# A change to a kernel

A Trainium2 kernel in raw Bass. Each change is traced through the code before it is run; then its result is given, and at the end why.

## The inputs

The reference program's inputs, by name, type and shape:

~~~text
x: float32 [1, 256, 512]
ctx_2048: float32 [1, 4096, 512]
L0_xattn_wq: float32 [512, 2048]
L0_xattn_wk: float32 [512, 512]
L0_xattn_wv: float32 [512, 512]
L0_xattn_wo: float32 [2048, 512]
L0_xattn_wk_ctx: float32 [512, 512]
L0_xattn_wv_ctx: float32 [512, 512]
L0_xattn_q_norm_w: float32 [128]
L0_xattn_k_norm_w: float32 [128]
L0_attn_W_in: float32 [2320, 512]
L0_attn_conv_w: float32 [1280, 4]
L0_attn_conv_b: float32 [1280]
L0_attn_dt_bias: float32 [16]
L0_attn_A_log: float32 [16]
L0_attn_D: float32 [16]
L0_attn_norm_weight: float32 [1024]
L0_attn_W_out: float32 [512, 1024]
L0_ffn_gate_w: float32 [512, 32]
L0_ffn_wg: float32 [32, 512, 192]
L0_ffn_wu: float32 [32, 512, 192]
L0_ffn_wd: float32 [32, 192, 512]
L0_ffn_sg: float32 [512, 384]
L0_ffn_su: float32 [512, 384]
L0_ffn_sd: float32 [384, 512]
~~~

## The kernel

This version passes the check below. Parts that the changes do not touch are left out, as marked.

~~~python
import numpy as np
import concourse.bass as bass
from concourse import mybir
F32 = mybir.dt.float32
F32R = mybir.dt.float32r
ALU = mybir.AluOpType
ACT = mybir.ActivationFunctionType
AX = mybir.AxisListType.X
P = 128
L, DM = 256, 512
TT = L // P
KD = DM // P
TC = 4096
NT = TC // P
NH, NKV, HD = 16, 4, 128
H2 = HD // 2
REP = NH // NKV
TK = TC + L
KTILES = TK // P
NPAIR = KTILES // 2
CH = 512
NCHK = TC // CH + 1
SCALE = 1.0 / float(np.sqrt(HD))
BATCH = 256
NBATCH = TC // BATCH
BT = BATCH // P
NCR = 3
PIECE = 1024
NPIECE = -(-TK // PIECE)
MASKED = -3.0e38
# ... lines 31 to 33 left out
NPT = 4
NEXP = 4
EXP_STEP = 1024
# ... lines 37 to 46 left out
NE, FE, TOPK, FS = 32, 192, 6, 384
NFS = FS // P
NFT = NFS + NE * FE // P
# ... lines 50 to 56 left out
class Region:
    def __init__(self, nc, base, size):
        self.nc, self.base, self.size, self.used = nc, base, size, 0
    def take(self, name, shape, dtype=F32, parts=P):
        n = 4 * int(np.prod(shape))
        n = (n + 31) // 32 * 32
        assert self.used + n <= self.size, (name, self.used, n, self.size)
        t = self.nc.alloc_sbuf_tensor_at(name, [parts, *shape], dtype, offset=self.base + self.used)
        self.used += n
        return t
    def again(self):
        return Region(self.nc, self.base, self.size)
class Port:
    def __init__(self, e):
        self.e = e
        self.seen = {}
    def wait_ge(self, sem, value):
        if self.seen.get(sem.name, 0) < value:
            self.seen[sem.name] = value
            self.e.wait_ge(sem, value)
class Plan:
    def __init__(self):
# ... lines 79 to 83 left out
        self.parts, self.part_number = [], {}
# ... lines 85 to 94 left out
        for qt in range(2):
            for c in LATE_CHUNKS:
                self.third.append(self.add(0, qt, c))
        waiting = [(0, qt, i) for i in range(NEXP) for qt in range(2)]
# ... lines 99 to 103 left out
        for h in range(NH):
            todo = (ahead if h == 0 else [(qt, c) for qt in range(2) for c in range(NCHK)]) if h + 1 < NH else []
            for kk in range(NPAIR):
                self.parts_in_step[h, kk] = [self.part(*waiting.pop(0)) for _ in range(EXPS_AT[kk]) if waiting]
                here = self.in_step[h, kk] = []
                for _ in range(min(SCORES_AT[kk], len(todo))):
                    qt, c = todo.pop(0)
                    here.append(self.add(h + 1, qt, c))
                    if c == NCHK - 1:
                        waiting += [(h + 1, qt, i) for i in range(NEXP)]
                if kk == SPREAD_AT:
# ... lines 115 to 122 left out
    def add(self, h, qt, c, bank=None):
        bank = self.next_bank() if bank is None else bank
        n = len(self.chunks)
        self.chunks.append((h, qt, c, bank))
        self.number[h, qt, c] = n
        self.bank_history[bank].append(("chunk", n))
        return n
    def part(self, h, qt, i):
        n = len(self.parts)
        self.parts.append((h, qt, i))
        self.part_number[h, qt, i] = n
        return n
    def before(self, bank, what):
        k = self.bank_history[bank].index(what)
        return self.bank_history[bank][k - 1] if k else None
    def last_chunk(self, h):
# ... lines 139 to 144 stand in the diff
    return ap.unsqueeze(2).to_broadcast([P, 4, n])
def build_program(nc, t):
    from contextlib import ExitStack
    ctx = ExitStack()
    with ctx:
        def sem(name):
            return ctx.enter_context(nc.semaphore(name))
        plan = Plan()
        base = (nc.sbuf_base + 31) // 32 * 32
        sizes = dict(keep=12288, k=34816, v=34816, spare=16096, s01=34816, s23=34816, pt=12288, q=32768)
        region, at = {}, base
        for name, size in sizes.items():
            region[name] = Region(nc, at, size)
            at += size
        assert at <= nc.sbuf_usable_end, (at, nc.sbuf_usable_end)
# ... lines 160 to 171 stand in the diff
        shifted = keep.take("shifted", [TT, 1])
        rstd = keep.take("rstd", [TT, 1])
        conv_w = keep.take("conv_w", [NCT, DCONV])
        conv_b = keep.take("conv_b", [NCT])
        nw = keep.take("nw", [DI // P])
        dt_bias = keep.take("dt_bias", [MH])
        a_log = keep.take("a_log", [MH])
        d_all = keep.take("d_all", [MH])
        ea = keep.take("ea", [MH])
        gate_w = keep.take("gate_w", [KD, NE])
        front = Region(nc, region["k"].base, region["k"].size + region["v"].size)
        xn = Region(nc, front.base, 4096).take("xn", [TT, DM])
# ... lines 184 to 188 left out
        xnT = front.take("xnT", [2, KD, L], F32R)
# ... lines 190 to 194 left out
        back = Region(nc, region["spare"].base, region["spare"].size + 2 * 34816 + region["pt"].size)
        w_ctx = [back.take("w_ctx_hi", [KD, 2, 512], F32R), back.take("w_ctx_lo", [KD, 2, 512], F32R)]
        ctx_raw = [back.take(f"ctx_raw{i}", [BT, KD, P]) for i in range(NCR)]
# ... lines 198 to 212 left out
        vN = Region(nc, region["v"].base, 34816).take("vN", [2, KTILES, HD], F32R)
        s_buf = [region["s01"].take(f"scores{i}", [TK]) for i in range(2)] + [region["s23"].take(f"scores{i}", [TK]) for i in range(2, 4)]
# ... lines 215 to 230 left out
        m23 = region["s23"].again()
# ... lines 232 to 236 left out
        x_pad = m23.take("x_pad", [NCT, PAD + L])
        xc = m23.take("xc", [NCT, L])
        gate = m23.take("gate", [TT, DI])
# ... lines 240 to 245 left out
        y = Region(nc, region["q"].base + 24576, 8192).take("y", [TT, DI])
        xD = Region(nc, region["v"].base + 24576, 8192).take("xD", [TT, DI])
        xds = Region(nc, region["k"].base + 5 * 6144, 4096).take("xds", [DI])
        ms = Region(nc, region["v"].base + 32768, 2048)
        conv_acc = [(ms if i < 2 else mv).take(f"conv_acc{i}", [L]) for i in range(4)]
        dtb = [keep.take(f"dt{i}", [TT, MH]) for i in range(9)]
        cs = keep.take("cs", [TT, MH])
        ecs = keep.take("ecs", [MH])
        dec0 = keep.take("dec0", [MH])
        g_m = [keep.take(f"g_m{i}", [P]) for i in range(2)]
        b_nat = keep.take("b_nat", [NS])
        junk = Region(nc, m23.base, 4096).take("junk", [DI])
        yT = Region(nc, m23.base + 4096, 8192).take("yT", [DI // P, L])
        ysum = keep.take("ysum", [TT, 1])
        yrs = keep.take("yrs", [TT, 1])
        rr = region["k"].again()
        e_raw = [rr.take(f"e_raw{i}", [3, 512]) for i in range(NRAW)]
        hq, hs = region["q"].again(), Region(nc, region["v"].base, 24576)
        fs = Region(nc, region["spare"].base, region["spare"].size)
        e_hl = [reg.take(f"e_hl{i}", [2, 3, 512], F32R) for i, reg in enumerate([hq, hq, hs, hs, fs])]
        over_xc = Region(nc, m23.base + 14464, 10240)
        fn = over_xc.take("fn", [TT, DM])
# ... lines 268 to 275 stand in the diff
        act_hl = [[fp.take(f"act{i}_{j}", [L], F32R) for j in range(2)] for i in range(3)]
        up_w = [fp.take(f"up_w{i}", [L]) for i in range(2)]
        scores_x = fs.take("scores_x", [TT, NE + 2])
        replaced = fs.take("replaced", [TT, NE + 2])
        top = fs.take("top", [TT, 8])
        cw = fs.take("cw", [TT, NE])
        csum = fs.take("csum", [TT, 1])
        crec = fs.take("crec", [TT, 1])
        cT = fs.take("cT", [L], parts=NE)
        consts = sem("consts")
        ln_stat, ln_rstd, ln_out, ln_turned = sem("ln_stat"), sem("ln_rstd"), sem("ln_out"), sem("ln_turned")
        w_ctx_in = wo_in = [sem(f"in_w_ctx_then_wo{k}") for k in range(KD)]
        first_in = [sem(f"in_first_then_e{s}") for s in range(BT)]
        ctx_in = [sem(f"in_ctx_then_e{i}") for i in range(NCR)]
# ... lines 290 to 299 stand in the diff
        ksq_done, kssq_done, krs_done, kn_done = sem("ksq"), sem("kssq"), sem("krs"), sem("kn")
        v_hi, v_lo, k_turned, ks_hi, ks_lo, k_tail = sem("v_hi"), sem("v_lo"), sem("k_turned"), sem("ks_hi"), sem("ks_lo"), sem("k_tail")
        w_hi, w_lo, xnT_hi, xnT_lo, rope_done = sem("w_hi"), sem("w_lo"), sem("xnT_hi"), sem("xnT_lo"), sem("rope_done")
        own_proj, own_sq, own_ssq, own_rs, own_nm, own_rot = (sem("own_" + n) for n in ("proj", "sq", "ssq", "rs", "nm", "rot"))
        own_turned, own_hi, own_lo, vself_hi, vself_lo = (sem("own_" + n) for n in ("turned", "hi", "lo", "vhi", "vlo"))
        scored, maxed, nmax, expd, pturned = sem("scored"), sem("maxed"), sem("nmax"), sem("expd"), sem("pturned")
        p_hi, p_lo, pv, inv, spread, rden_done = sem("p_hi"), sem("p_lo"), sem("pv"), sem("inv"), sem("spread"), sem("rden_done")
        ho, oT_hi, oT_lo = sem("ho"), sem("oT_hi"), sem("oT_lo")
        wo_hi_done, wo_lo_d, wo_lo_p, wo_done, x1 = sem("wo_hi_done"), sem("wo_lo_dve"), sem("wo_lo_pool"), sem("wo_done"), sem("x1")
        uT_done, ea_done, pads_w_out, zp, gated_z = (sem(n) for n in ("uT_done", "ea_done", "pads_w_out", "zp", "gated_z"))
        dt_mm, dtc, dt_exp, xp, xpad_done, conv, xc_done = (sem(n) for n in ("dt_mm", "dtc", "dt_exp", "xp", "xpad_done", "conv", "xc_done"))
        cs_done, gm_bt, gq, bnat_st, xt, xr = (sem(n) for n in ("cs_done", "gm_bt", "gq", "bnat_st", "xt", "xr"))
        dec_exp, drow, dsub_d, dsub_a, dec_e, dmask = (sem(n) for n in ("dec_exp", "drow", "dsub_dve", "dsub_act", "dec_e", "dmask"))
# ... lines 313 to 320 stand in the diff
            return divmod(i - FIRST_OWN, 2)
        def ctx_arrived(b):
            return ctx_in[b % NCR], 16 * (b // NCR + (1 if b % NCR else 0))
# ... lines 324 to 341 left out
        def pe_program(e):
            pe = Port(e)
            def three(dst, lhs, rhs, first=True, last=True):
                for m, (a, w) in enumerate(PRODUCTS):
                    done = e.matmul(dst, lhs(a), rhs(w), start=first and m == 0, stop=last and m == 2)
                return done
# ... lines 348 to 365 left out
            def turn(i):
# ... lines 367 to 370 left out
                for g in range(NKV):
                    done = e.transpose(bank[tb][:, g * P:(g + 1) * P], k_normed[z][:, g * HD:(g + 1) * HD], ident[:, :])
                done.then_inc(k_turned, 1)
            def own_project(n):
# ... lines 375 to 382 left out
                for k in range(KD):
                    done = three(bank[6][:, :], lambda a: xnT[:, a, k, tt * P:(tt + 1) * P], lambda w: w_hl[c % 2][:, w, k, :],
# ... lines 385 to 394 left out
                    done = e.transpose(bank[7][:, h * P:(h + 1) * P], normed[z][:, h * HD:(h + 1) * HD], ident[:, :])
                done.then_inc(own_turned, 1)
# ... lines 397 to 403 stand in the diff
                if i >= 1:
                    turn(i - 1)
# ... lines 406 to 408 left out
                if 0 <= n < NSTEP and half == 0:
                    own_project(n)
# ... lines 411 to 417 stand in the diff
                pe.wait_ge(own_lo, NSTEP - TT)
                wait_bank_after(pe, b, ("chunk", s))
                three(bank[b][:, 0:n], lambda a: qT[a][:, h, qt * P:(qt + 1) * P], lambda w: kT[:, w, lo:lo + n]).then_inc(scored, 1)
            def turn_weights(h, kk):
                n, z = h * NPAIR + kk, h % 2
# ... lines 423 to 427 left out
                elif n == 1:
                    pe.wait_ge(ks_lo, NT - 1)
# ... lines 430 to 435 stand in the diff
            def weigh(n):
                h, kk = divmod(n, NPAIR)
                g, z = h // REP, h % 2
                ring = pT[n % NPT]
                pe.wait_ge(p_lo, n + 1)
                pe.wait_ge(v_in[kk // 4], 16 * (g + 1))
                if kk == 0:
                    if h == 0:
                        pe.wait_ge(ks_lo, NT)
                    elif h == 1:
# ... lines 446 to 454 stand in the diff
                pe.wait_ge(inv, 4 * (h + 1))
                wait_bank_after(pe, b, ("spread", h))
                e.matmul(bank[b][:, 0:L], ones[:, :], diag[h % 2][:, :, :].rearrange("p a b -> p (a b)"), start=True, stop=True).then_inc(spread, 1)
# ... lines 458 to 462 left out
            for h in range(NH):
                for kk in range(NPAIR):
                    turn_weights(h, kk)
                    for s in plan.in_step[h, kk]:
                        score(s)
                    n = h * NPAIR + kk
                    if n >= LAG:
                        weigh(n - LAG)
                    if kk == SPREAD_AT:
                        spread_sums(h)
            for n in range(NH * NPAIR - LAG, NH * NPAIR):
                weigh(n)
            for tt in range(TT):
                wait_bank_after(pe, tt, None)
                for h in range(NH):
# ... lines 478 to 483 left out
                    for m, (a, w) in enumerate([(0, wo_hi), (0, wo_lo), (1, wo_hi)]):
# ... lines 485 to 487 left out
            def project_z(tt, c):
# ... lines 489 to 493 left out
                else:
                    pe.wait_ge(p_lo, NH * NPAIR)
# ... lines 496 to 630 left out
            def up(j):
                w = e_hl[j % NHL]
                pe.wait_ge(e_lo, j + 1)
                pe.wait_ge(fT_l, 4)
                if j >= 3:
                    pe.wait_ge(prod, j - 2)
# ... lines 637 to 640 left out
                for m, b in enumerate(GATE_UP[j % 3]):
                    for k in range(KD):
                        done = three(bank[b][:, 0:L], lambda a: w[:, a, m, k * P:(k + 1) * P], lambda x: fT_hl[x][:, k, :], k == 0, k == KD - 1)
                    done.then_inc(upped, 1)
            def down(j):
                w = e_hl[j % NHL]
                pe.wait_ge(act_lo, j + 1)
                if j == 0:
                    pe.wait_ge(x2, 2)
# ... lines 650 to 656 stand in the diff
                    pe.wait_ge(topk, 18)
                    pe.wait_ge(x2, 2)
                    for tt in range(TT):
                        done = e.transpose(bank[4][0:NE, tt * P:(tt + 1) * P], cw[:, tt, :], ident[:, :])
# ... lines 661 to 663 left out
            for j in range(NFT - DOWN_LAG, NFT):
                down(j)
        def dve_program(e):
# ... lines 667 to 675 left out
            def rest_of_k(i):
                slot, s, tb = (i // BT) % 2, i % BT, 4 + i % 2
                dve.wait_ge(ks_hi, i + 1)
                hi_at, lo_at = (k_stage[slot][:, :, j, s * P:(s + 1) * P] for j in range(2))
                e.scalar_tensor_tensor(out=lo_at, in0=bank[tb][:, :].rearrange("p (g t) -> p g t", g=NKV), scalar=k_w[:, 0:1], in1=hi_at,
                                       op0=ALU.mult, op1=ALU.subtract).then_inc(ks_lo, 1)
            def after(i):
                z, slot, s = i % 2, (i // BT) % 2, i % BT
# ... lines 684 to 697 left out
            def own_split(n):
# ... lines 699 to 703 left out
                hi, lo = (k_self[0][:, :, to], k_self[1][:, :, to]) if c == 0 else (qT[j][:, 4 * (c - 2):4 * (c - 1), to] for j in range(2))
                dve.wait_ge(own_hi, m + 1)
                e.tensor_tensor(lo, src, hi, ALU.subtract).then_inc(own_lo, 1)
# ... lines 707 to 731 left out
            for i in range(NT):
# ... lines 733 to 738 left out
                        dve.wait_ge(xnT_hi, tt + 1)
                        e.tensor_tensor(xnT[:, 1, :, tt * P:(tt + 1) * P], bank[6 + tt][:, :].rearrange("p (k t) -> p k t", k=KD),
                                        xnT[:, 0, :, tt * P:(tt + 1) * P], ALU.subtract).then_inc(xnT_lo, 1)
# ... lines 742 to 748 stand in the diff
                    split_w(n // TT + 1)
                if 1 <= n <= NSTEP and half == 0:
                    own_split(n - 1)
                if 0 <= n < NSTEP and half == 0:
                    own_rotate(n)
            def evict(s):
                h, qt, c, b = plan.chunks[s]
# ... lines 756 to 773 stand in the diff
                dve.wait_ge(maxed, max(plan.number[h, qt, c] for c in range(NCHK)) + 1)
                e.reduce_max(row_max[row][:, :], chunk_max[row][:, :], AX).then_inc(nmax, 1)
                dve.wait_ge(nmax, 2 * m + 1)
                e.tensor_scalar(neg_max[row][:, :], row_max[row][:, :], -SCALE, None, ALU.mult).then_inc(nmax, 1)
            def invert_sums(h):
                z = h % 2
                dve.wait_ge(expd, max(plan.part_number[h, qt, NEXP - 1] for qt in range(2)) + 1)
# ... lines 781 to 784 left out
                for qt in range(2):
                    e.tensor_scalar(diag[z][:, qt, :], ident[:, :], rden[z][:, qt, 0:1], None, ALU.mult).then_inc(inv, 1)
            def finish_head(h):
                z = h % 2
                dve.wait_ge(rden_done, h + 1)
                dve.wait_ge(pv, (h + 1) * NPAIR)
                if h >= 2:
                    dve.wait_ge(oT_lo, h - 1)
                e.tensor_tensor(head_out[z][:, :], bank[5 + z][:, 0:L], rden_all[z][:, :], ALU.mult).then_inc(ho, 1)
# ... lines 794 to 802 left out
            for qt in range(2):
# ... lines 804 to 808 left out
            for h in range(NH):
                for kk in range(NPAIR):
# ... lines 811 to 814 left out
                    tb, ring = (3, 4, 7)[n % 3], pT[n % NPT]
                    e.tensor_tensor(ring[1][:, :], bank[tb][:, :], ring[0][:, :], ALU.subtract).then_inc(p_lo, 1)
# ... lines 817 to 862 left out
            for n, lo in enumerate(PAIRS):
                dve.wait_ge(xpad_done, n + 1)
                dve.wait_ge(pads_w_out, 1)
                for j in range(DCONV):
                    for i in range(2):
                        ct, z = lo + i, 2 * (n % 2) + i
                        if j == 0:
                            if n >= 2:
                                dve.wait_ge(xc_done, 2 * (n - 2) + i + 1)
                            e.tensor_scalar(conv_acc[z][:, :], x_pad[:, ct, 0:L], conv_w[:, ct, 0:1], None, ALU.mult).then_inc(conv, 1)
# ... lines 873 to 964 left out
            def rest_of_e(j):
                src, dst = e_raw[j % NRAW], e_hl[j % NHL]
                dve.wait_ge(e_hi, j + 1)
                e.tensor_tensor(dst[:, 1], src[:, :, :], dst[:, 0], ALU.subtract).then_inc(e_lo, 1)
# ... lines 969 to 985 left out
            for tt in range(TT):
                e.max(top[:, tt, :], scores_x[:, tt, :]).then_inc(topk, 1)
            for tt in range(TT):
                dve.wait_ge(topk, 1 + tt)
                e.tensor_copy(top[:, tt, TOPK:8], scores_x[:, tt, NE:NE + 2]).then_inc(topk, 1)
            for tt in range(TT):
                dve.wait_ge(topk, 3 + tt)
                e.match_replace(replaced[:, tt, :], top[:, tt, :], scores_x[:, tt, :], -4.0).then_inc(topk, 1)
            for tt in range(TT):
                dve.wait_ge(topk, 5 + tt)
                e.tensor_scalar(replaced[:, tt, 0:NE], replaced[:, tt, 0:NE], -3.0, None, ALU.is_lt).then_inc(topk, 1)
            for tt in range(TT):
                dve.wait_ge(topk, 7 + tt)
                e.tensor_tensor(cw[:, tt, :], replaced[:, tt, 0:NE], scores_x[:, tt, 0:NE], ALU.mult).then_inc(topk, 1)
            for tt in range(TT):
                dve.wait_ge(topk, 9 + tt)
                e.reduce_sum(csum[:, tt, :], cw[:, tt, :], AX).then_inc(topk, 1)
            for tt in range(TT):
                dve.wait_ge(topk, 11 + tt)
                e.tensor_scalar(csum[:, tt, :], csum[:, tt, :], 1e-20, None, ALU.add).then_inc(topk, 1)
            for tt in range(TT):
                dve.wait_ge(topk, 13 + tt)
                e.reciprocal(crec[:, tt, :], csum[:, tt, :]).then_inc(topk, 1)
            for tt in range(TT):
                dve.wait_ge(topk, 15 + tt)
                e.tensor_scalar(cw[:, tt, :], cw[:, tt, :], crec[:, tt, :], None, ALU.mult).then_inc(topk, 1)
            def weigh_up(j):
                if j < NFS:
                    return
# ... lines 1015 to 1021 stand in the diff
                    for p0, ex in ((0, ex0), (H2, ex1)):
                        done = e.tensor_tensor(up_w[j % 2][p0:p0 + H2, :], src[p0:p0 + H2, :], comb[p0:p0 + H2, ex, :], ALU.mult)
                done.then_inc(up_weighted, 1)
            def gate_up(j):
                z = j % 2
                dve.wait_ge(silu, j + 1)
                if j >= NFS:
                    dve.wait_ge(up_weighted, j - NFS + 1)
                    up_half = up_w[z][:, :]
                else:
                    dve.wait_ge(upped, 2 * j + 2)
                    up_half = bank[GATE_UP[j % 3][1]][:, 0:L]
                e.tensor_tensor(hid[z][1][:, :], hid[z][0][:, :], up_half, ALU.mult).then_inc(prod, 1)
            def rest_of_act(j):
                dve.wait_ge(act_hi, j + 1)
                e.tensor_tensor(act_hl[j % 3][1][:, :], hid[j % 2][1][:, :], act_hl[j % 3][0][:, :], ALU.subtract).then_inc(act_lo, 1)
            rest_of_e(2)
            for j in range(NFT):
# ... lines 1040 to 1043 left out
                if j == 0:
                    dve.wait_ge(rl_ct, 3)
                    e.tensor_copy(cT[:, :], bank[4][0:NE, 0:L]).then_inc(topk, 1)
# ... lines 1047 to 1054 stand in the diff
            def split_ctx(i):
                b, s, z = i // BT, i % BT, i % 2
                if b == 0:
                    act.wait_ge(first_in[s], 16)
# ... lines 1059 to 1062 left out
                e.copy(ctx_hl[z][:, 0], ctx_raw[b % NCR][:, s]).then_inc(ctx_hi, 1)
            def main_of_k(i):
                b, s, tb = i // BT, i % BT, 4 + i % 2
                slot = b % 2
                act.wait_ge(k_turned, i + 1)
                act.wait_ge(sides_in, 64)
                if b >= 2:
                    act.wait_ge(k_out[slot], 16 * (b // 2))
                e.activation(k_stage[slot][:, :, 0, s * P:(s + 1) * P], bank[tb][:, :].rearrange("p (g t) -> p g t", g=NKV), ACT.Copy,
                             scale=k_w[:, 0:1]).then_inc(ks_hi, 1)
            def after(i):
                b, s, z = i // BT, i % BT, i % 2
                slot = b % 2
# ... lines 1076 to 1079 left out
                if b >= 2:
                    act.wait_ge(v_out[slot], 16 * (b // 2))
                elif i == 0:
                    act.wait_ge(wc_lo, KD)
                e.copy(v_stage[slot][:, :, 0, s, :], bank[2 + z][:, :].rearrange("p (g d) -> p g d", g=NKV)).then_inc(v_hi, 1)
# ... lines 1085 to 1090 left out
            def own_split(n):
# ... lines 1092 to 1098 left out
                hi = k_self[0][:, :, to] if c == 0 else qT[0][:, 4 * (c - 2):4 * (c - 1), to]
                e.copy(hi, bank[7][:, :].rearrange("p (h t) -> p h t", h=4)).then_inc(own_hi, 1)
# ... lines 1101 to 1115 left out
            for i in range(NT):
# ... lines 1117 to 1119 left out
                    for tt in range(TT):
                        act.wait_ge(ln_turned, tt + 1)
                        e.copy(xnT[:, 0, :, tt * P:(tt + 1) * P], bank[6 + tt][:, :].rearrange("p (k t) -> p k t", k=KD)).then_inc(xnT_hi, 1)
# ... lines 1123 to 1129 stand in the diff
                    split_w(n // TT + 1)
                if 1 <= n <= NSTEP and half == 0:
                    own_split(n - 1)
# ... lines 1133 to 1136 left out
            act.wait_ge(own_lo, NSTEP - TT)
            tail = TC - BATCH
            e.copy(kT[:, :, tail:TC], k_stage[(NBATCH - 1) % 2][:, 0]).then_inc(k_tail, 1)
# ... lines 1140 to 1146 stand in the diff
                e.activation(s_buf[row][:, lo:hi], s_buf[row][:, lo:hi], ACT.Exp, bias=neg_max[row][:, 0:1], scale=SCALE,
                             accum_out=sums[z][:, qt, i:i + 1]).then_inc(expd, 1)
            def finish_head(h):
# ... lines 1150 to 1152 left out
            def main_of_wo(i):
                act.wait_ge(wo_in[i // WO_HEADS], 32)
                act.wait_ge(pturned, H15 * NPAIR)
# ... lines 1156 to 1158 left out
            for h in range(NH):
                z = h % 2
                for kk in range(NPAIR):
                    n = h * NPAIR + kk
                    if h == H15 and kk >= WO_FROM:
                        main_of_wo(kk - WO_FROM)
                    tb, ring = (3, 4, 7)[n % 3], pT[n % NPT]
# ... lines 1166 to 1168 left out
                    else:
                        for slot in range(2):
                            act.wait_ge(k_out[slot], 16 * NBATCH // 2)
                            act.wait_ge(v_out[slot], 16 * NBATCH // 2)
                    e.copy(ring[0][:, :], bank[tb][:, :]).then_inc(p_hi, 1)
                    for p in plan.parts_in_step[h, kk]:
                        exponential(p)
                    if kk == LAG - 1 and h:
                        finish_head(h - 1)
                    if kk == SPREAD_AT:
                        act.wait_ge(spread, h + 1)
                        e.copy(rden_all[z][:, :], bank[plan.spread_bank[h]][:, 0:L]).then_inc(rden_done, 1)
# ... lines 1181 to 1191 left out
            e.activation(ex_, ac_, ACT.Exp, scale=-1.0).then_inc(dt_exp, 1)
# ... lines 1193 to 1197 left out
            for n, lo in enumerate(PAIRS):
                act.wait_ge(xp, n + 1)
                e.copy(x_pad[:, lo:lo + 2, PAD:], bank[n % 3][:, :].rearrange("p (c t) -> p c t", c=2)).then_inc(xpad_done, 1)
                for i in range(2):
                    act.wait_ge(conv, 8 * n + 7 + i)
                    e.activation(xc[:, lo + i, :], conv_acc[2 * (n % 2) + i][:, :], ACT.Silu, bias=conv_b[:, lo + i:lo + i + 1]).then_inc(xc_done, 1)
# ... lines 1204 to 1210 left out
            def decay_rows(tt, c):
# ... lines 1212 to 1214 left out
                e.activation(rows, rows, ACT.Exp, scale=1.0).then_inc(dec_e, 1)
# ... lines 1216 to 1222 left out
                e.activation(rows, rows, ACT.Exp, scale=-1.0).then_inc(dec_e, 1)
# ... lines 1224 to 1237 left out
            def main_of_e(j):
                act.wait_ge(e_in[j % NRAW], ctx_total[j % NRAW] + 16 * (j // NRAW + 1))
                if j >= NHL:
                    act.wait_ge(downed, j - NHL + 1)
                e.copy(e_hl[j % NHL][:, 0], e_raw[j % NRAW][:, :, :]).then_inc(e_hi, 1)
# ... lines 1243 to 1252 left out
            e.activation(scores_x[:, :, 0:NE], bank[3][:, 0:TT * NE].rearrange("p (t e) -> p t e", t=TT), ACT.Sigmoid).then_inc(sg_done, 1)
            main_of_e(2)
            def silu_of(j):
                act.wait_ge(upped, 2 * j + 1)
                if j >= 2:
                    act.wait_ge(prod, j - 1)
                e.activation(hid[j % 2][0][:, :], bank[GATE_UP[j % 3][0]][:, 0:L], ACT.Silu).then_inc(silu, 1)
            def main_of_act(j):
                act.wait_ge(prod, j + 1)
                if j >= 3:
                    act.wait_ge(downed, j - 2)
                e.copy(act_hl[j % 3][0][:, :], hid[j % 2][1][:, :]).then_inc(act_hi, 1)
            for j in range(NFT):
# ... lines 1266 to 1268 left out
                if j + 3 < NFT:
                    main_of_e(j + 3)
            main_of_act(NFT - 1)
        def pool_program(e):
            pool = Port(e)
# ... lines 1274 to 1289 stand in the diff
            def split_ctx(i):
                b, s, z = i // BT, i % BT, i % 2
                pool.wait_ge(ctx_hi, i + 1)
                e.tensor_tensor(ctx_hl[z][:, 1], ctx_raw[b % NCR][:, s], ctx_hl[z][:, 0], ALU.subtract).then_inc(ctx_lo, 1)
            def rope_tables(i):
                j = 1 - i
                w = w_norm[:, j, :]
                pool.wait_ge(sides_in, 64)
                for tt in range(TT):
                    e.tensor_tensor(rope[:, tt, j, 0, :], rope_raw[:, tt, 0, :], w, ALU.mult).then_inc(rope_done, 1)
                    for a, b in ((0, H2), (H2, 0)):
                        e.tensor_tensor(rope[:, tt, j, 1, a:a + H2], rope_raw[:, tt, 1, a:a + H2], w[:, b:b + H2], ALU.mult).then_inc(rope_done, 1)
            split_ctx(0)
            for i in range(NT):
                if i + 1 < NT:
                    split_ctx(i + 1)
                if i == 0:
                    for tt in range(TT):
                        inverse_std(tt, tt)
# ... lines 1309 to 1316 stand in the diff
                    pool.wait_ge(own_ssq, 2 * m + 2)
                    e.tensor_tensor(rs[n % 2][:, :], ssq[n % 2][:, :], power[:, 0:4], ALU.pow).then_inc(own_rs, 1)
            def finish_head(h):
# ... lines 1320 to 1325 left out
            for h in range(NH):
                for kk in range(NPAIR):
                    if h == H15 and kk >= WO_FROM:
                        rest_of_wo(kk - WO_FROM)
                    if kk == LAG - 1 and h:
                        finish_head(h - 1)
            finish_head(H15)
            for i in range(NPAIR - WO_FROM, NH):
# ... lines 1334 to 1347 left out
                e.tensor_tensor(yrs[:, tt, :], ysum[:, tt, :], power[:, 0:1], ALU.pow).then_inc(yrs_done, 1)
            inverse_std(4, 0)
            inverse_std(5, 1)
# ... lines 1351 to 1359 stand in the diff
                if b < NBATCH:
                    if b >= NCR:
                        sp.wait_ge(ctx_lo, BT * (b - NCR + 1))
                    e.dma_start(ctx_raw[b % NCR][:, :, :, :], t["ctx"][:, b * BT:(b + 1) * BT]).then_inc(ctx_in[b % NCR], 16)
            def load_w(c):
                if c < NW:
                    if c:
                        sp.wait_ge(w_lo, c)
                    e.dma_start(w_raw[:, :, :], t["w_qkv"][:, c]).then_inc(w_raw_in, 16)
            def spill(b):
                slot = b % 2
                sp.wait_ge(ks_lo, BT * (b + 1))
                e.dma_start(k_spill[:, :, :, b * BATCH:(b + 1) * BATCH].rearrange("g l p t -> p g l t"),
                            k_stage[slot][:, :, :, :].bitcast(F32)).then_inc(k_out[slot], 16)
                sp.wait_ge(v_lo, BT * (b + 1))
                e.dma_start(v_spill[:, :, :, b * BT:(b + 1) * BT, :].rearrange("g l p t d -> p g l (t d)"),
                            v_stage[slot][:, :, :, :, :].bitcast(F32).rearrange("p g l t d -> p g l (t d)")).then_inc(v_out[slot], 16)
            def spill_self():
                sp.wait_ge(own_lo, TT)
                sp.wait_ge(vself_lo, TT)
                for j in range(2):
                    e.dma_start(k_spill[:, j, :, TC:TK].rearrange("g p t -> p g t"), k_self[j][:, :, :].bitcast(F32)).then_inc(self_out, 16)
                    for tt in range(TT):
                        e.dma_start(v_spill[:, j, :, NBATCH * BT + tt, :].rearrange("g p d -> p g d"),
                                    v_self[j][:, tt, :].bitcast(F32).rearrange("p (g d) -> p g d", g=NKV)).then_inc(self_out, 16)
            def load_k(g, i, lo=None, hi=None):
                lo, hi = lo or i * PIECE, hi or min((i + 1) * PIECE, TK)
                e.dma_start(kT[:, :, lo:hi].bitcast(F32), k_spill[g][:, :, lo:hi].rearrange("l p t -> p l t")).then_inc(k_in[i], 16)
            def load_v(g, i):
                lo, hi = i * PIECE // P, min((i + 1) * PIECE, TK) // P
                e.dma_start(vN[:, :, lo:hi, :].bitcast(F32).rearrange("p l t d -> p l (t d)"),
                            v_spill[g][:, :, lo:hi, :].rearrange("l p t d -> p l (t d)")).then_inc(v_in[i], 16)
            def wait_spilled(out, i):
                if i == NPIECE - 1:
                    sp.wait_ge(self_out, 96)
                else:
                    for slot in range(2):
                        sp.wait_ge(out[slot], 16 * (i + 1) * PIECE // BATCH // 2)
            e.dma_start(w_ctx_raw[:, 0], t["w_ctx"][:, 0]).then_inc(w_ctx_in[0], 16)
            e.dma_start(ctx_raw[0][:, 0], t["ctx"][:, 0]).then_inc(first_in[0], 16)
            for k in range(1, KD):
# ... lines 1401 to 1413 stand in the diff
                if i >= 1 and (i - 1) % BT == BT - 1:
                    spill((i - 1) // BT)
                if i == 0:
                    load_w(1)
                n, half = step_of(i)
                if half == 1 and n % TT == 0 and n >= 0:
                    load_w(n // TT + 2)
                if n == 2 * TT and half == 0:
                    spill_self()
                if n == NSTEP:
                    sp.wait_ge(own_lo, NSTEP - TT)
                    for p in ((0, 1), (2, NPIECE - 1))[half]:
                        wait_spilled(k_out, p)
                        load_k(0, p)
            sp.wait_ge(own_lo, NSTEP - TT)
            sp.wait_ge(k_out[0], 16 * (NBATCH // 2))
            sp.wait_ge(k_out[1], 16 * (NBATCH // 2 - 1))
            load_k(0, NPIECE - 2, (NPIECE - 2) * PIECE, TC - BATCH)
            spill(NBATCH - 1)
            for p in (0, 1, 2, NPIECE - 1, NPIECE - 2):
                wait_spilled(v_out, p)
                load_v(0, p)
            for h in range(NH):
                for kk in range(NPAIR):
                    for s in plan.in_step[h, kk]:
                        h1, qt, c, _ = plan.chunks[s]
                        g = h1 // REP
                        if h1 % REP == REP - 1 and qt == 1 and g + 1 < NKV and (c % 2 == 1 or c == NCHK - 1):
                            sp.wait_ge(scored, s + 1)
                            if g == 0:
                                wait_spilled(k_out, c // 2)
                            load_k(g + 1, c // 2)
                    n = h * NPAIR + kk - LAG
                    if n >= 0:
                        h0, k0 = divmod(n, NPAIR)
                        g = h0 // REP
                        if h0 % REP == REP - 1 and g + 1 < NKV and (k0 % 4 == 3 or k0 == NPAIR - 1):
                            sp.wait_ge(pv, n + 1)
                            load_v(g + 1, k0 // 4)
                if h == NH - 2:
# ... lines 1454 to 1456 left out
                    e.dma_start(dt_bias[:, :], t["dt_bias"].partition_broadcast(P)).then_inc(small_in, 16)
                    e.dma_start(a_log[:, :], t["a_log"].partition_broadcast(P)).then_inc(small_in, 16)
                    e.dma_start(d_all[:, :], t["d"].partition_broadcast(P)).then_inc(small_in, 16)
                    e.dma_start(gate_w[:, :, :], t["gate_w"]).then_inc(small_in, 16)
                    sp.wait_ge(scored, len(plan.chunks))
# ... lines 1462 to 1464 left out
            sp.wait_ge(pv, NH * NPAIR)
            e.dma_start(w_xa[:, :, :], t["w_in"][:, :, DI:2 * DI]).then_inc(w_xa_in, 16)
            e.dma_start(w_z[:, :, :], t["w_in"][:, :, 0:DI]).then_inc(w_z_in, 16)
            sp.wait_ge(wo_done, TT)
            e.dma_start(w_out[:, :, :], t["w_out"]).then_inc(w_out_in, 16)
            def load_e(j):
                if j < NFT:
# ... lines 1472 to 1483 stand in the diff
                load_e(j + NRAW)
            for j in range(NFT):
# ... lines 1486 to 1495 stand in the diff
            sp.wait_ge(out_sent, 16 * TT)
            for slot in range(2):
                sp.wait_ge(k_out[slot], 16 * NBATCH // 2)
                sp.wait_ge(v_out[slot], 16 * NBATCH // 2)
            sp.wait_ge(self_out, 96)
# ... lines 1501 to 1560 left out
~~~

## The check

Each version is built for the chip and then run in the instruction-level simulator with its race detector on. The run must end, and the outputs must be finite and agree with the reference within bounds. A version can fail by a data race, a semaphore race, a deadlock, NaN or inf, wrong values, a read of memory that it has not written, or a refusal by the build. The simulator fills memory that was never written with NaN and refuses most reads of bytes that still belong to an earlier tile.

## Change 1, to the kernel above

~~~diff
--- before.py
+++ after.py
@@ -139,6 +139,12 @@
         return max(self.number[h, qt, c] for qt in range(2) for c in range(NCHK))
     def part_of(self, kt):
         return min(kt * P // EXP_STEP, NEXP - 1)
+def keys_of(qt, c):
+    if c < NCHK - 1:
+        return CH
+    return L if qt else P
+def seen(kt, qt):
+    return qt == 1 or kt < KTILES - 1
 def heads(ap):
     return ap.rearrange("p (h d) -> p h d", h=4)
 def per_head(ap, n=HD):
@@ -160,12 +166,13 @@
         bank = [ctx.enter_context(nc.psum_tensor(f"bank{i}", [P, 512], F32)) for i in range(8)]
         k_spill = nc.dram_tensor("k_spill", (NKV, 2, HD, TK), F32).ap()
         v_spill = nc.dram_tensor("v_spill", (NKV, 2, P, KTILES, HD), F32).ap()
+        c_spill = nc.dram_tensor("c_spill", (NE, L), F32).ap()
         keep = region["keep"]
         x_sb = keep.take("x_sb", [TT, DM])
         ident = keep.take("ident", [P])
         ones = keep.take("ones", [P])
         upto = keep.take("upto", [P])
-        causal = keep.take("causal", [3 * P])
+        causal = keep.take("causal", [2 * P])
         power = keep.take("power", [P])
         stats = keep.take("stats", [TT, 6])
         moments = keep.take("moments", [TT, 2])
@@ -268,8 +275,6 @@
         fT = over_xc.take("fT", [KD, L])
         over_gate = Region(nc, m23.base + 24704, 8192)
         fT_hl = [over_gate.take("fT_hi", [KD, L], F32R), over_gate.take("fT_lo", [KD, L], F32R)]
-        over_yT = Region(nc, m23.base, 8192)
-        flat_c = [over_yT.take(f"flat_c{i}", [4 * L], parts=1) for i in range(2)]
         comb = region["s01"].again().take("comb", [NE, L])
         fp = region["pt"].again()
         hid = [[fp.take(f"hid{i}_{j}", [L]) for j in range(2)] for i in range(2)]
@@ -290,10 +295,11 @@
         x_in, sides_in, w_raw_in = sem("in_x"), sem("in_sides"), sem("in_w_raw")
         k_out, v_out = [sem(f"out_k{i}") for i in range(2)], [sem(f"out_v{i}") for i in range(2)]
         self_out = sem("out_self")
-        k_in, v_in = [sem(f"in_k{i}") for i in range(NPIECE)], [sem(f"in_v{i}") for i in range(NPIECE)]
+        k_in, v_in = [sem(f"in_k{i}_then_comb") for i in range(NPIECE)], [sem(f"in_v{i}_then_comb") for i in range(NPIECE)]
         small_in, w_xb_in = sem("in_small"), sem("in_w_xb")
         w_xa_in, w_z_in, w_out_in = sem("in_w_xa"), sem("in_w_z"), sem("in_w_out")
-        e_in, flat_in = ctx_in + first_in, [sem(f"in_flat{i}") for i in range(2)]
+        e_in, c_out = ctx_in + first_in, sem("out_c")
+        comb_in, comb_total = (k_in + v_in)[:NE // 4], 16 * NKV
         ctx_total = [16 * (NBATCH // NCR)] * NCR + [16] * BT
         out_sent = sem("out_x")
         wc_hi, wc_lo, ctx_hi, ctx_lo, ctx_proj = sem("wc_hi"), sem("wc_lo"), sem("ctx_hi"), sem("ctx_lo"), sem("ctx_proj")
@@ -313,8 +319,8 @@
         xds_off, st_yo, ydiag, yrow, xD1 = (sem(n) for n in ("xds_off", "st_yo", "ydiag", "yrow", "xD1"))
         y_turned, yT_done, ysq_done, ys2, yrs_done, yp, x2 = (sem(n) for n in ("y_turned", "yT_done", "ysq_done", "ys2", "yrs_done", "yp", "x2"))
         fT_h, fT_l, rl_ct, sg_done, sent, topk = (sem(n) for n in ("fT_h", "fT_l", "rl_ct", "sg_done", "sent", "topk"))
-        e_hi, e_lo, upped, silu, up_weighted, prod, act_hi, act_lo, downed, comb_done, o_done = (
-            sem(n) for n in ("e_hi", "e_lo", "upped", "silu", "weighted", "prod", "act_hi", "act_lo", "downed", "comb_done", "o_done"))
+        e_hi, e_lo, upped, silu, up_weighted, prod, act_hi, act_lo, downed, last_down, o_done = (
+            sem(n) for n in ("e_hi", "e_lo", "upped", "silu", "weighted", "prod", "act_hi", "act_lo", "downed", "last_down", "o_done"))
         def own_index(n):
             return n if n < TT else n - TT
         def step_of(i):
@@ -397,7 +403,7 @@
             for i in range(NT):
                 project(i)
                 if i == 1:
-                    pe.wait_ge(consts, 8)
+                    pe.wait_ge(consts, 7)
                     for tt in range(TT):
                         pe.wait_ge(ln_out, tt + 1)
                         turn_rows(tt, tt, xn)
@@ -411,7 +417,7 @@
             def score(s):
                 h, qt, c, b = plan.chunks[s]
                 g, lo = h // REP, c * CH
-                n = CH if c < NCHK - 1 else L
+                n = keys_of(qt, c)
                 pe.wait_ge(k_in[c // 2], 16 * (g + 1))
                 if g == 0 and c // 2 == NPIECE - 2:
                     pe.wait_ge(k_tail, 1)
@@ -430,6 +436,8 @@
                 else:
                     pe.wait_ge(maxed, plan.first[3] + 1)
                 for i, (kt, qt) in enumerate([(kt, qt) for kt in (2 * kk, 2 * kk + 1) for qt in range(2)]):
+                    if not seen(kt, qt):
+                        continue
                     pe.wait_ge(expd, plan.part_number[h, qt, plan.part_of(kt)] + 1)
                     done = e.transpose(bank[tb][:, i * P:(i + 1) * P], s_buf[2 * z + qt][:, kt * P:(kt + 1) * P], ident[:, :])
                 done.then_inc(pturned, 1)
@@ -446,9 +454,12 @@
                         pe.wait_ge(maxed, plan.first[6] + 1)
                     else:
                         pe.wait_ge(ho, h - 1)
-                for i, kt in enumerate((2 * kk, 2 * kk + 1)):
-                    done = three(bank[5 + z][:, 0:L], lambda v: vN[:, v, kt, :], lambda p: ring[p][:, i * L:(i + 1) * L],
-                                 kt == 0, kt == KTILES - 1)
+                order = (1, 0) if kk == NPAIR - 1 else (0, 1)
+                for i in order:
+                    kt = 2 * kk + i
+                    q0 = 0 if seen(kt, 0) else P
+                    done = three(bank[5 + z][:, q0:L], lambda v: vN[:, v, kt, :], lambda p: ring[p][:, i * L + q0:(i + 1) * L],
+                                 kt == 0, kt == KTILES - 2)
                 done.then_inc(pv, 1)
             def spread_sums(h):
                 b = plan.spread_bank[h]
@@ -650,7 +661,10 @@
                     pe.wait_ge(topk, 19)
                 for tt in range(TT):
                     done = three(bank[4 + tt][:, :], lambda a: act_hl[j % 3][a][:, tt * P:(tt + 1) * P], lambda d: w[:, d, 2, :], j == 0, j == NFT - 1)
-                done.then_inc(downed, 1)
+                    if j == NFT - 1:
+                        done.then_inc(last_down, 1)
+                if j < NFT - 1:
+                    done.then_inc(downed, 1)
             for j in range(NFT):
                 up(j)
                 if j == 0:
@@ -742,7 +756,7 @@
                 if i >= 1:
                     rest_of_k(i - 1)
                 after(i)
-                if i == 0:
+                if i == 1:
                     split_w(0)
                 n, half = step_of(i)
                 if half == 1 and n % TT == 0 and n >= 0:
@@ -756,18 +770,20 @@
                 row, lo = 2 * (h % 2) + qt, c * CH
                 dve.wait_ge(scored, s + 1)
                 if h == 1:
-                    for slot in range(2):
-                        dve.wait_ge(k_out[slot], 16 * NBATCH // 2)
-                        dve.wait_ge(v_out[slot], 16 * NBATCH // 2)
                     dve.wait_ge(k_turned, NT)
-                    dve.wait_ge(k_tail, 1)
+                    dve.wait_ge(k_out[0], 16 * NBATCH // 2)
+                    if qt:
+                        dve.wait_ge(k_out[1], 16 * NBATCH // 2)
+                        dve.wait_ge(v_out[0], 16 * NBATCH // 2)
+                        dve.wait_ge(k_tail, 1)
                 elif h >= 2:
                     dve.wait_ge(pturned, (h - 1) * NPAIR)
                 if c < NCHK - 1:
                     e.tensor_scalar(s_buf[row][:, lo:lo + CH], bank[b][:, 0:CH], 1.0, None, ALU.mult, ALU.max,
                                     accum_out=chunk_max[row][:, c:c + 1]).then_inc(maxed, 1)
                 else:
-                    e.tensor_tensor_reduce(out=s_buf[row][:, lo:lo + L], in0=bank[b][:, 0:L], in1=causal[:, (1 - qt) * P:(3 - qt) * P], scale=1.0,
+                    n = keys_of(qt, c)
+                    e.tensor_tensor_reduce(out=s_buf[row][:, lo:lo + n], in0=bank[b][:, 0:n], in1=causal[:, (1 - qt) * P:(1 - qt) * P + n], scale=1.0,
                                            scalar=MASKED, op0=ALU.add, op1=ALU.max, accum_out=chunk_max[row][:, c:c + 1]).then_inc(maxed, 1)
             def maximum(h, qt):
                 row, m = 2 * (h % 2) + qt, 2 * h + qt
@@ -1015,7 +1031,8 @@
                 ex0, ex1 = expert_parts(j)
                 src = bank[GATE_UP[j % 3][1]][:, 0:L]
                 dve.wait_ge(upped, 2 * j + 2)
-                dve.wait_ge(comb_done, ex1 // 4 + 1)
+                dve.wait_ge(comb_in[ex0 // 4], comb_total + 16)
+                dve.wait_ge(comb_in[ex1 // 4], comb_total + 16)
                 if ex0 == ex1:
                     done = e.tensor_tensor(up_w[j % 2][:, :], src, comb[:, ex0, :], ALU.mult)
                 else:
@@ -1047,8 +1064,8 @@
                 if 1 <= j and j + 2 < NFT:
                     rest_of_e(j + 2)
             rest_of_act(NFT - 1)
-            dve.wait_ge(downed, NFT)
-            for tt in range(TT):
+            for tt in range(TT):
+                dve.wait_ge(last_down, tt + 1)
                 e.tensor_tensor(fn[:, tt, :], x_sb[:, tt, :], bank[4 + tt][:, :], ALU.add).then_inc(o_done, 1)
         def act_program(e):
             act = Port(e)
@@ -1123,7 +1140,7 @@
                 if i >= 1:
                     main_of_k(i - 1)
                 after(i)
-                if i == 0:
+                if i == 1:
                     split_w(0)
                 n, half = step_of(i)
                 if half == 1 and n % TT == 0 and n >= 0:
@@ -1140,7 +1157,7 @@
             def exponential(p):
                 h, qt, i = plan.parts[p]
                 row, z = 2 * (h % 2) + qt, h % 2
-                lo, hi = i * EXP_STEP, (i + 1) * EXP_STEP if i < NEXP - 1 else TK
+                lo, hi = i * EXP_STEP, (i + 1) * EXP_STEP if i < NEXP - 1 else (NCHK - 1) * CH + keys_of(qt, NCHK - 1)
                 act.wait_ge(nmax, 2 * (2 * h + qt) + 2)
                 if h >= 2:
                     act.wait_ge(ho, h - 1)
@@ -1274,16 +1291,15 @@
             e.memset(ident[:, :], 0.0).then_inc(consts, 1)
             e.memset(ones[:, :], 1.0).then_inc(consts, 1)
             e.memset(causal[:, 0:2 * P], 0.0).then_inc(consts, 1)
-            e.memset(causal[:, 2 * P:], MASKED).then_inc(consts, 1)
             e.memset(power[:, :], -0.5).then_inc(consts, 1)
-            pool.wait_ge(consts, 5)
+            pool.wait_ge(consts, 4)
             e.affine_select(out=ident[:, :], in_=ident[:, :], compare_op=ALU.not_equal, fill=1.0, base=0, pattern=[[-1, P]],
                             channel_multiplier=1).then_inc(consts, 1)
             e.affine_select(out=upto[:, :], in_=ones[:, :], compare_op=ALU.is_ge, fill=0.0, base=0, pattern=[[1, P]],
                             channel_multiplier=-1).then_inc(consts, 1)
             e.affine_select(out=causal[:, P:2 * P], in_=causal[:, P:2 * P], compare_op=ALU.is_ge, fill=MASKED, base=0, pattern=[[-1, P]],
                             channel_multiplier=1).then_inc(consts, 1)
-            pool.wait_ge(consts, 8)
+            pool.wait_ge(consts, 7)
             def inverse_std(n, tt):
                 pool.wait_ge(ln_stat, 3 * n + 3)
                 e.tensor_tensor(rstd[:, tt, :], shifted[:, tt, :], power[:, 0:1], ALU.pow).then_inc(ln_rstd, 1)
@@ -1309,8 +1325,8 @@
                 z = i % 2
                 pool.wait_ge(kssq_done, 2 * i + 2)
                 e.tensor_tensor(k_rs[z][:, :], k_ssq[z][:, :], power[:, 0:4], ALU.pow).then_inc(krs_done, 1)
-                if i < 2:
-                    rope_tables(i)
+                if 1 <= i < 3:
+                    rope_tables(i - 1)
                 n, half = step_of(i)
                 if 0 <= n < NSTEP and half == 0 and n // TT != 1:
                     m = own_index(n)
@@ -1351,9 +1367,6 @@
             pool.wait_ge(yp, 2)
             for i in range(2):
                 e.memset(scores_x[:, :, NE + i:NE + i + 1], -1.0 - i).then_inc(sent, 1)
-            for q in range(NE // 4):
-                pool.wait_ge(flat_in[q % 2], 16 * (q // 2 + 1))
-                e.partition_broadcast(comb[:, 4 * q:4 * q + 4, :].rearrange("p e t -> p (e t)"), flat_c[q % 2][0:1, :]).then_inc(comb_done, 1)
         def sp_program(e):
             sp = Port(e)
             def load_ctx(b):
@@ -1401,13 +1414,13 @@
                 e.dma_start(w_ctx_raw[:, k], t["w_ctx"][:, k]).then_inc(w_ctx_in[k], 16)
             e.dma_start(ctx_raw[0][:, 1], t["ctx"][:, 1]).then_inc(first_in[1], 16)
             e.dma_start(x_sb[:, :, :], t["x"]).then_inc(x_in, 16)
+            load_ctx(1)
+            load_w(0)
+            load_ctx(2)
             e.dma_start(rope_raw[:, :, :, :], t["rope"]).then_inc(sides_in, 16)
             e.dma_start(w_norm[:, 0, :], t["q_norm_w"].partition_broadcast(P)).then_inc(sides_in, 16)
             e.dma_start(w_norm[:, 1, :], t["k_norm_w"].partition_broadcast(P)).then_inc(sides_in, 16)
             e.dma_start(k_w[:, :], t["k_norm_w"].rearrange("(p a) -> p a", a=1)).then_inc(sides_in, 16)
-            load_w(0)
-            for b in range(1, NCR):
-                load_ctx(b)
             for i in range(NT):
                 if (i + 1) % BT == BT - 1 and i + 1 < NT:
                     load_ctx((i + 1) // BT + NCR)
@@ -1472,12 +1485,13 @@
                     if j >= NRAW:
                         sp.wait_ge(e_lo, j - NRAW + 1)
                     e.dma_start(e_raw[j % NRAW][:, :, :], t["experts"][j]).then_inc(e_in[j % NRAW], 16)
-            def fetch_weights(q):
-                if q < NE // 4:
-                    sp.wait_ge(topk, 19)
-                    if q >= 2:
-                        sp.wait_ge(comb_done, q - 1)
-                    e.dma_start(flat_c[q % 2][0:1, :].rearrange("o (e t) -> o e t", e=4), cT[4 * q:4 * q + 4, :]).then_inc(flat_in[q % 2], 16)
+            def broadcast_weights():
+                sp.wait_ge(topk, 19)
+                e.dma_start(c_spill, cT[:, :]).then_inc(c_out, 16)
+                sp.wait_ge(c_out, 16)
+                for q in range(NE // 4):
+                    e.dma_start(comb[:, 4 * q:4 * q + 4, :].rearrange("p e t -> p (e t)"),
+                                c_spill[4 * q:4 * q + 4, :].rearrange("e t -> (e t)").partition_broadcast(P)).then_inc(comb_in[q], 16)
             for j in range(NRAW):
                 load_e(j)
             for j in range(3):
@@ -1486,10 +1500,7 @@
                 if 1 <= j and j + 2 < NFT:
                     load_e(j + 2 + NRAW)
                 if j == 0:
-                    fetch_weights(0)
-                    fetch_weights(1)
-                if j < NE // 4:
-                    fetch_weights(j + 2)
+                    broadcast_weights()
             for tt in range(TT):
                 sp.wait_ge(o_done, tt + 1)
                 e.dma_start(t["out"][:, tt], fn[:, tt, :]).then_inc(out_sent, 16)
~~~

### Trace

1. The hunks in diff order.
 - `keys_of` and `seen`: 128 keys for qt 0 in chunk 8; tile 33 hidden from qt 0.
 - `c_spill` added in DRAM; `causal` goes from 384 to 256 columns.
 - `flat_c` removed.
 - `k_in`/`v_in` reused as `comb_in`; `flat_in` becomes `c_out`; `comb_done` becomes `last_down`.
 - PE: `consts` 7; `score` width; a transpose skipped; `weigh` order and columns; `down` increments.
 - DVE: `split_w(0)` at i 1; `evict` waits and width; `weigh_up` waits; per-tt final add.
 - ACT: `split_w(0)` at i 1; last Exp width.
 - Pool: one memset fewer; `rope_tables` later; the partition broadcast gone.
 - SP: startup DMA order; `broadcast_weights`.

2. Constants. Four memsets now increment `consts` (ident, ones, causal, power), so `pool.wait_ge(consts, 4)` is exact. Three affine_selects bring it to 7, which the Pool and PE waits use. For qt 0, `causal[:, P:2P]` is the triangle. For qt 1, `causal[:, 0:2P]` is zeros then triangle. The old third block only masked tile 33 for qt 0, which is no longer scored. The mask is right.

3. Scores of chunk 8. lo = 4096. For qt 0, n = 128: the matmul, reduce and Exp cover 4096:4224, since `(NCHK - 1) * CH + keys_of` = 4096+128. For qt 1 they cover 4096:4352. `chunk_max` still gets nine columns and the sums get four parts. Columns 4224:4352 of a qt 0 row are unwritten; does anything read them? The transpose at kk = 16, kt = 33, qt = 0 was the reader, and `if not seen(kt, qt): continue` skips it. That closes it on the printed reads.

4. The skipped transpose leaves columns 256:384 of bank tb unwritten at kk = 16, yet `e.copy(ring[0][:, :], bank[tb][:, :])` reads all 512. First occurrence: n = 16, tb = 4. Step n = 13 put all four transposes in bank 4, so those columns hold finite old exponentials. At n = 33, tb = 3, written whole at n = 30. Written-bits cleared by the other transposes leave data in place: the Trainium skill's PSUM page says only bits are cleared. The stale columns become ring columns 256:384, and `ring[1]` subtracts them finitely. `weigh` reads i = 1 from i*L+q0 = 384, so they are never multiplied. `done` is still the qt 1 transpose of kt 33, the last in PE order.

5. `weigh`. kk = 0: kt 0 starts bank 5+z over 0:256, then kt 1 adds. A middle trip, kk = 8, adds kt 16 and 17. kk = 16 uses order (1, 0): kt 33 adds into 128:256 without start, then kt 32 covers 0:256 with stop because `kt == KTILES - 2`. The start at kt 0 set the bits over both halves, so the partial matmul accumulates. `pv` rides the final kt 32 matmul, and PE matmuls complete in program order per the Trainium skill's TensorE page. Does kt 33 arrive in time? `v_in[16 // 4]` is piece 4, tiles 32 and 33. Closed.

6. Startup. SP now issues load_ctx(1), load_w(0), load_ctx(2), then the four side loads. load_w(0) has no w_lo wait, and the context loads wait only for b >= 3, so nothing blocks the sides that ACT's `main_of_k(0)` wants at 64. In the loop at i = 0, load_ctx(3) needs `ctx_lo` 2 and load_w(1) needs `w_lo` 1. The latter now comes after `after(1)` on ACT and DVE. Could that need SP? Contexts 0 and 1 and the sides are already issued; batches 0 and 1 do not wait on a spill. No cycle there.

7. If own step 0 fell at i = 0, PE would wait for w_lo while DVE waits in `own_rotate(0)` for own_sq, which needs own_project(0), a cycle. But the own projections read xnT, whose source rows PE turns only at `if i == 1`, so the passing code has FIRST_OWN at least 1. There PE runs turn(0) before own_project(0), and DVE reaches split_w(0) after `after(1)`. For rope, `rope_tables(0)` runs at i = 1 and `rope_tables(1)` at i = 2, with the same arguments and counts. Pool needs kssq of the same i, printed before its rope work. The count own_rotate waits for is left out; with n = 0 at i >= 1 nothing printed makes Pool wait on a later DVE step.

8. `evict` for h = 1 is the sharpest removal: qt 0 (row 2) waits only k_turned and k_out[0]; qt 1 (row 3) adds k_out[1], v_out[0], k_tail; v_out[1] is gone. Each slot gets 8 spills, so 128 = `16 * NBATCH // 2` is the full total. Do the stages lie where these waits assume? In `back`, row 2 is 16096+34816 = 50912 to 68320, row 3 runs to 85728, and pt to 98016. The printed takes are 16384*2 + 3*4096 = 45056. Then ctx_hl (8192), k_stage (2*8192), v_stage (2*8192) and temporaries follow in left-out lines.

9. If the stages follow 16 KiB of ctx_hl and temporaries, they start at 61440: k0 61440, k1 69632, v0 77824, v1 86016 to 94208. Then row 2 holds k0 only, row 3 holds k1, v0 and the end of nothing else, and v1 lies in pt, matching the four waits exactly. If they followed ctx_hl directly at 53248, k1 would straddle 68320 and the waits would be short. The deciding offsets are left out, so this remains a risk, not a finding. For v1 in pt, ACT waits both v_out slots before its early ring[0] copies, and DVE's ring[1] follows p_hi. ctx_hl readers and k_normed precede the last k_turned on PE.

10. Reused semaphores. NPIECE = 5, so `comb_in` is k_in[0..4] and v_in[0..2]. For g = 0, k pieces 0, 1, 2, 4 and the separate piece 3 load once each; g = 1..3 add one each at c = 1, 3, 5, 7, 8. v pieces likewise at k0 = 3, 7, 11, 15, 16. Each totals 64 = `comb_total`. The comb DMA starts after topk 19, far behind the PE waits of 64, so 80 means exactly the fifth DMA has landed. No two are in flight together on one semaphore.

11. Broadcast. topk is 9*2 = 18 plus the cT copy = 19. SP writes c_spill, then `sp.wait_ge(c_out, 16)` completes before the reads. The source is [4, 256] flattened to 1024 and broadcast to 128 partitions; the destination is 1024 contiguous elements. Shapes agree, and a repeated source is legal by the DMA page. comb takes 32768 of 34816 bytes. Its old writer was likewise behind topk 19. `weigh_up` waits for both ex0//4 and ex1//4. Removing Pool's broadcasts removes their waits on both sides, so no SP wait on `comb_done` is left in print. load_e still follows the same order.

12. Ending. At j = 50, `last_down` rises once after bank 4 and once after bank 5. DVE reads bank 4 at 1 while PE may write bank 5: distinct banks, no collision. `downed` stops at 50; the largest printed waits, j-2 and j-NHL+1, stay below it. fn[tt] goes out only after o_done tt+1.

13. Weighing: counts, shapes and accumulation all close. The riskiest new access is DVE's write of rows 2 and 3 over the stages, held by `dve.wait_ge(k_out[0], ...)` and the qt 1 waits, with a consistent layout but unprinted offsets. The stale PSUM columns are closed by `i * L + q0`. The forecast is a pass, with a data race at `evict` as the main alternative.

Verdict before the run: it passes the check (chance of passing: 85 in 100).

### Result

The version passed the check. It also gave the right result on a Trainium2 chip.

## Why change 1 passed

A near version failed with a semaphore race:

~~~text
SemaphoreRace: DVE (I-10216) waits for semaphore $138 in_comb >= 16, which can be met by SP (I-13019) (incremented it to 16) and also by SP (I-13026) (incremented it to 128): on hardware the wait may pass after either.
~~~

From that version to this one:

~~~diff
--- before.py
+++ after.py
@@ -296,8 +296,9 @@
         k_out, v_out = [sem(f"out_k{i}") for i in range(2)], [sem(f"out_v{i}") for i in range(2)]
         self_out = sem("out_self")
-        k_in, v_in = [sem(f"in_k{i}") for i in range(NPIECE)], [sem(f"in_v{i}") for i in range(NPIECE)]
+        k_in, v_in = [sem(f"in_k{i}_then_comb") for i in range(NPIECE)], [sem(f"in_v{i}_then_comb") for i in range(NPIECE)]
         small_in, w_xb_in = sem("in_small"), sem("in_w_xb")
         w_xa_in, w_z_in, w_out_in = sem("in_w_xa"), sem("in_w_z"), sem("in_w_out")
-        e_in, c_out, comb_in = ctx_in + first_in, sem("out_c"), sem("in_comb")
+        e_in, c_out = ctx_in + first_in, sem("out_c")
+        comb_in, comb_total = (k_in + v_in)[:NE // 4], 16 * NKV
         ctx_total = [16 * (NBATCH // NCR)] * NCR + [16] * BT
         out_sent = sem("out_x")
@@ -1031,5 +1032,6 @@
                 src = bank[GATE_UP[j % 3][1]][:, 0:L]
                 dve.wait_ge(upped, 2 * j + 2)
-                dve.wait_ge(comb_in, 16 * (ex1 // 4 + 1))
+                dve.wait_ge(comb_in[ex0 // 4], comb_total + 16)
+                dve.wait_ge(comb_in[ex1 // 4], comb_total + 16)
                 if ex0 == ex1:
                     done = e.tensor_tensor(up_w[j % 2][:, :], src, comb[:, ex0, :], ALU.mult)
@@ -1490,5 +1492,5 @@
                 for q in range(NE // 4):
                     e.dma_start(comb[:, 4 * q:4 * q + 4, :].rearrange("p e t -> p (e t)"),
-                                c_spill[4 * q:4 * q + 4, :].rearrange("e t -> (e t)").partition_broadcast(P)).then_inc(comb_in, 16)
+                                c_spill[4 * q:4 * q + 4, :].rearrange("e t -> (e t)").partition_broadcast(P)).then_inc(comb_in[q], 16)
             for j in range(NRAW):
                 load_e(j)
~~~

The easiest place to break is the new broadcast. SP starts eight DMAs in a row, one for each q in `range(NE // 4)`, with no wait between them. The near version counted all eight on one semaphore, `comb_in`, and DVE waited for `16 * (ex1 // 4 + 1)`.

The message shows the first such wait, `in_comb >= 16`, met by I-13019 or by I-13026, which brought the count to 128 = 8 * 16. A DMA's 16 comes from engines that finish independently, and the Trainium skill's DMA page says completion is not FIFO per issuing engine and asks for one semaphore per in-flight slot. So 16 did not show that group 0 of `comb` had landed.

This version increments `comb_in[q]`, with `comb_in` = `(k_in + v_in)[:NE // 4]`: five plus three, so eight semaphores. Each has had four loads before, one per KV group, so it stands at 64 = `16 * NKV`. The broadcast follows `sp.wait_ge(topk, 19)`, long after those loads. `dve.wait_ge(comb_in[ex1 // 4], comb_total + 16)`, and its twin for `ex0`, ask for 80, which only that one group's DMA can complete.

The trace in hindsight. Step 10 decided it: eight semaphores, 64 on each, 80 needed, no two broadcasts sharing one.

Step 9 is false in "row 3 holds k1, v0 and the end of nothing else". On its own assumed offsets k0 runs 61440 to 69632 and row 2 ends at 68320, so the last 1312 bytes of k0 lie in row 3; v0 ends at 86016, 288 bytes past row 3's end at 85728. The qt 1 waits include `k_out[0]`, so its conclusion about the waits still stands.

Steps 7 and 9 rested on left-out lines, the value of `FIRST_OWN` and the stage offsets. The pass settles that the checker met no deadlock or race there; it does not confirm the guessed offsets.

To carry over. When a change issues several DMAs without waits between them and a consumer waits for one of them, check that no other of them increments the semaphore of that one; when an older semaphore is reused, recount its earlier increments and check that the new DMA's increment is ordered after each earlier wait on it or after the increments that wait counted.
